# A change to a kernel

A Trainium2 kernel in raw Bass. Each change is traced through the code before it is run; then its result is given, and at the end why.

## The inputs

From the reference program:

~~~python
kernel_name = 'mk_cond_seq_d1_seqx_r2_18eb6f'
_drawn_inputs = setup_inputs
def setup_inputs(seed: int=0):
    np.random.seed(seed)
    _w = jnp.asarray
    def _rec_inputs():
        import jax
        import jax.numpy as jnp
        _rk = jax.random.key(seed)
        x = -0.0003929 + 0.9999 * jax.random.normal(jax.random.fold_in(_rk, 1), (8, 512, 512), jnp.float32)
        _lenS = 512 - jax.random.randint(jax.random.fold_in(_rk, 7), (8,), 0, max(1, 512 // 4) + 1, jnp.int32)
        _lenS2 = 512 - jax.random.randint(jax.random.fold_in(_rk, 8), (8,), 0, max(1, 512 // 4) + 1, jnp.int32)
        cond_256 = -0.0209273 + 1.04763 * jax.random.normal(jax.random.fold_in(_rk, 11), (8, 128), jnp.float32)
        return (x, cond_256)
    x, cond_256 = _rec_inputs()
    def _L0_cond_setup():
        import jax, jax.numpy as jnp
        import numpy as np
        EPS = 1e-06
        def act_quant(x):
            scale = 127.0 / jnp.clip(jnp.max(jnp.abs(x), axis=-1, keepdims=True), 1e-05, None)
            return jnp.clip(jnp.round(x * scale), -128.0, 127.0) / scale
        def weight_quant(w):
            scale = 1.0 / jnp.clip(jnp.mean(jnp.abs(w)), 1e-05, None)
            return jnp.clip(jnp.round(w * scale), -1.0, 1.0) / scale
        key = jax.random.key(seed)
        k0, k1, k2, k3, k4 = jax.random.split(key, 5)
        B, S, D, FF, C = (4, 2048, 512, 2048, 128)
        return {'x': jax.random.normal(k0, (B, S, D), jnp.float32), 'cond': jax.random.normal(k1, (B, C), jnp.float32), 'norm_w': jax.random.normal(k2, (D, C), jnp.float32) * 0.02, 'up_w': jax.random.normal(k3, (2 * FF, D), jnp.float32) * 0.02, 'down_w': jax.random.normal(k4, (D, FF), jnp.float32) * 0.02}
    _L0_cond_all = _L0_cond_setup()
    _L0_cond_in = {k: v for k, v in _L0_cond_all.items() if k in ('norm_w', 'up_w', 'down_w')}
    del _L0_cond_all
    return {'x': x, 'cond_256': cond_256, 'L0_cond_norm_w': _L0_cond_in['norm_w'], 'L0_cond_up_w': _L0_cond_in['up_w'], 'L0_cond_down_w': _L0_cond_in['down_w']}
def setup_inputs(seed=0):
    import zlib
    import numpy as np
    out = dict(_drawn_inputs(seed))
    spreads = {}
    factors = {}
    for name, (base, spread) in spreads.items():
        noise = np.random.default_rng([zlib.crc32(name.encode()), seed]).standard_normal(out[name].shape)
        drawn = base * np.exp(spread * noise) if base else spread * noise
        out[name] = jnp.asarray(drawn.astype(out[name].dtype))
    for name, factor in factors.items():
        out[name] = (out[name] * factor).astype(out[name].dtype)
    return out
~~~

## The kernel

This version passes the check below. Parts that the changes do not touch are left out, as marked.

~~~python
import concourse.bass as bass
from concourse import mybir
from contextlib import ExitStack
def gated_ffn_program(nc, x, cond, norm_w, up_w, down_w, out):
    F32, F16, I32 = mybir.dt.float32, mybir.dt.float16, mybir.dt.int32
    ALU, ACT, AX = mybir.AluOpType, mybir.ActivationFunctionType, mybir.AxisListType
    P = nc.NUM_PARTITIONS
    B, T, D = x.shape
    C = cond.shape[1]
    FF = down_w.shape[1]
    KT = D // P
    TT = T // P
    FT = FF // P
    VG = 2
    VC = 3
    LAST = B - 1
    BEFORE = LAST - 1
    H = T // 2
    KP = KT // 2
# ... lines 20 to 25 left out
    QMAX, QMIN, QEPS = 127.0, -128.0, 1e-5
    NA, NB = 7, 7
    A11, S1, S2, S4, A12, S3, A22 = range(NA)
# ... lines 29 to 34 stand in the diff
    MIX = 6
    X_CUTS = [(0, 3), (3, 4)]
    K_ORDER = [0, 2, 1, 3]
# ... lines 38 to 42 left out
    PAIR_ORDER = [(EARLY // 2 + i) % PAIRS for i in range(PAIRS)]
    QUANT_FROM = 2
    MAX_GROUPS = [(0, 2), (2, 4), (6, 3), (9, 3), (12, 3), (15, 1)]
    MAX_OPS = 2 * len(MAX_GROUPS) - 1
    MAX_AFTER = {s + n - 1: j for j, (s, n) in enumerate(MAX_GROUPS)}
    DOWN_AFTER = {10: 0, 12: 1, 13: 2, 14: 3}
    STAGED_AT = {0: 0, 1: 1, 3: 2, 5: 3}
    BY_TILE_FROM = 6
    WSTAGE = 3
    SQUARES_AT = {2: (0, 1), 3: (2, 3)}
    RMS_AT, REFINE_AT, NORMALISE_AT = 4, 5, 5
    XT_AT = {6: 0, 7: 1, 8: 2, 11: 3}
    XF_AT = {6: 0, 7: 1, 10: 2, 11: 3}
# ... lines 56 to 66 stand in the diff
    dw_v = down_w.rearrange("(k p) (a f) -> k a p f", p=P, a=2)
    SLOT = 2 * NA * KP * P
    scratch = nc.dram_tensor("w_scratch", (FT - KEPT, P, SLOT), F16, kind="Internal").ap()
    ctx = ExitStack()
    with ctx:
# ... lines 72 to 75 left out
        def sem(name):
            return ctx.enter_context(nc.semaphore(name))
# ... lines 78 to 85 left out
        xin = sb("xin", [P, TT, D], F32)
# ... lines 87 to 97 left out
        ones = sb("ones", [P, P], F32)
        c_w = sb("c_w", [P, FT * VG], F32)
        inv_w = sb("inv_w", [P, FT * VG], F32)
        c_all = sb("c_all", [P, B * FT * VC], F32)
        c_b = sb("c_b", [P, B], F32)
# ... lines 103 to 106 left out
        ss, ms, neg_half, r_pow, r_a, r_b, rstd, amax, amax_inv, qscale, dq = [
# ... lines 108 to 110 left out
        dwsum = sb("dwsum", [P, PIECES], F32)
# ... lines 112 to 121 left out
        nw = h[:, (FT - 1) * T:FT * T].rearrange("p (k c) -> p k c", k=KT)
# ... lines 123 to 125 left out
        def is_first(b):
            return isinstance(b, int) and b == 0
# ... lines 128 to 169 left out
        X = pb("X")
# ... lines 171 to 178 left out
        norm_w_loaded = sem("norm_w_loaded")
# ... lines 180 to 185 left out
        scl_ready = sem("scl_ready")
        x0_loaded = [sem(f"x0_loaded{t}") for t in range(TT)]
        x_loaded = sem("x_loaded")
        squares_ready = sem("squares_ready")
        ms_ready = sem("ms_ready")
# ... lines 191 to 196 stand in the diff
        xmix_steps = sem("xmix_steps")
        xhi_ready = sem("xhi_ready")
        xlo_ready = sem("xlo_ready")
        w_loaded = [sem(f"w_loaded{i}") for i in range(WSTAGE)]
        w_steps = sem("w_steps")
        w_scale_ready = sem("w_scale_ready")
        mix_steps = sem("mix_steps")
# ... lines 204 to 210 left out
        c_ready = sem("c_ready")
        dw_loaded = [sem(f"dw_loaded{i}") for i in range(2)]
        dw_sums = sem("dw_sums")
        dw_total_psum = sem("dw_total_psum")
# ... lines 215 to 256 left out
        def _(sp):
            def load_w(p):
                if p >= WSTAGE:
                    sp.wait_ge(mix_steps, MIX * (p - WSTAGE) + 2)
                sp.dma_start(wst[:, p % WSTAGE], up_v[p]).then_inc(w_loaded[p % WSTAGE], 16)
            def store_slot(s):
                sp.wait_ge(wlo0_ready, s + 1)
                sp.wait_ge(wlo_ready, (NC - 1) * (s + 1))
                sp.dma_start(scratch[s - KEPT], wslots[:, slot_of(s), :]).then_inc(w_stored[(s - KEPT) % RING], 16)
            def load_slot(b, s):
                sp.wait_ge(gate_psum, FT * b + (s - RING + 1 if s >= KEPT + RING else s - RING + 1 - KEPT))
                sp.dma_start(wslots[:, slot_of(s), :], scratch[s - KEPT]).then_inc(w_in[(s - KEPT) % RING], 16)
            def load_dw(i, n):
                k, a = divmod(i, 2)
                if n >= 2 and n < PIECES + 2:
                    sp.wait_ge(dw_sums, n - 1)
                elif n >= PIECES + 2:
                    sp.wait_ge(dw_rounded, n - PIECES - 1)
                sp.dma_start(dwb[:, i % 2, :], dw_v[k, a]).then_inc(dw_loaded[i % 2], 16)
            def load_x(b):
                sp.dma_start(xin[:, :, :], x_block(x_v, b)).then_inc(x_loaded, 16)
            def load_xres(b, t):
                sp.dma_start(xres[:, t % 2, :], x_tile(x_v, b, t)).then_inc(xres_loaded[t % 2], 16)
            def store_y(b, t):
                sp.wait_ge(y_done, TT * b + (t + 1))
                sp.dma_start(x_tile(out_v, b, t), ystage[:, t % 2, :]).then_inc(ystage_free[t % 2], 16)
            def batch(b, first=False, final=False):
                load_slot(b, 7)
                if not final:
                    sp.wait_ge(xT_psum, KT * b + KT)
# ... lines 287 to 299 left out
                if first:
                    load_dw(7, PIECES + 7)
                for s in range(10, 15):
                    load_slot(b, s)
                if final:
# ... lines 305 to 311 left out
                load_xres(b - 1, 3)
                load_slot(b + 1, 5)
# ... lines 314 to 324 stand in the diff
            load_dw(0, 0)
            load_dw(1, 1)
            for s in range(FT):
                if s + WSTAGE < FT:
                    load_w(s + WSTAGE)
                if s % 2 and s // 2 + 2 < PIECES:
# ... lines 331 to 342 stand in the diff
            batch(LAST, final=True)
            sp.wait_ge(xT_psum, KT * B)
            load_x(LAST)
            for t in range(TT):
                store_y(BEFORE, t)
                if t + 2 < TT:
                    load_xres(BEFORE, t + 2)
            for t in range(TT):
                sp.wait_ge(y_done, TT * LAST + t + 1)
                sp.dma_start(out_v[LAST, :, t, :], ytail[:, t, :]).then_inc(tail_stored, 16)
            for i in range(2):
                sp.wait_ge(ystage_free[i], 16 + 16 * LAST * TT // 2)
            sp.wait_ge(tail_stored, 16 * TT)
        @block.gpsimd
        def _(pool):
# ... lines 358 to 364 left out
            pool.tensor_scalar(minus16[:, :], ident[:, :], -1.0, 1.0, ALU.mult, ALU.mult).then_inc(consts_ready, 1)
            pool.tensor_copy(ident16[:, :], ident[:, :]).then_inc(consts_ready, 1)
            def rsqrt(b):
                pool.wait_ge(ms_ready, b + 1)
                pool.tensor_tensor(r_pow[:, :], ms[:, :], neg_half[:, :], ALU.pow).then_inc(pow_ready, 1)
            def w_mix(p):
# ... lines 371 to 375 left out
                pool.tensor_scalar(f[:, A21:A22 + 1, :].rearrange("p a n -> p (a n)"), wst[:, p % WSTAGE, 1, :],
                                   inv_w[:, VG * p + 1:VG * p + 2], 1.0, ALU.mult, ALU.mult).then_inc(mix_steps, 1)
                pool.tensor_scalar(f[:, A11:A12 + 1:A12 - A11, :],
                                   wst[:, p % WSTAGE, 0, :].rearrange("p (a n) -> p a n", a=2),
                                   inv_w[:, VG * p:VG * p + 1], 1.0, ALU.mult, ALU.mult).then_inc(mix_steps, 1)
                pool.wait_ge(mix_steps, done + 1)
                pool.tensor_tensor(f[:, S1, :], f[:, A21, :], f[:, A22, :], ALU.add).then_inc(mix_steps, 1)
                pool.wait_ge(mix_steps, done + 2)
                pool.tensor_tensor(f[:, S3, :], f[:, A11, :], f[:, A21, :], ALU.subtract).then_inc(mix_steps, 1)
                pool.wait_ge(mix_steps, done + 3)
                pool.tensor_tensor(f[:, S2, :], f[:, S1, :], f[:, A11, :], ALU.subtract).then_inc(mix_steps, 1)
                pool.wait_ge(mix_steps, done + 5)
                pool.tensor_tensor(f[:, S4, :], f[:, A12, :], f[:, S2, :], ALU.subtract).then_inc(mix_steps, 1)
# ... lines 389 to 394 left out
            def x_mix(b, kp):
                f = xf_of(b, kp).rearrange("p (a t) -> p a t", a=NB)
                done = 8 * b + 4 * kp
                pool.wait_ge(xf_ready, KT * b + (2 * kp + 2))
                pool.tensor_tensor(f[:, T3, :], f[:, B22, :], f[:, B12, :], ALU.subtract).then_inc(xmix_steps, 1)
                pool.tensor_tensor(f[:, T1, :], f[:, B12, :], f[:, B11, :], ALU.subtract).then_inc(xmix_steps, 1)
                pool.wait_ge(xmix_steps, done + 2)
                pool.tensor_tensor(f[:, T2, :], f[:, B22, :], f[:, T1, :], ALU.subtract).then_inc(xmix_steps, 1)
                pool.wait_ge(xmix_steps, done + 3)
                pool.tensor_tensor(f[:, T4, :], f[:, B21, :], f[:, T2, :], ALU.subtract).then_inc(xmix_steps, 1)
            def down_clip(i):
                pool.wait_ge(dw_loaded[i % 2], 16 * (PIECES // 2 + i // 2 + 1))
                pool.wait_ge(dw_scale_ready, 1)
                pool.tensor_scalar(dwb[:, i % 2, :], dwb[:, i % 2, :], sw[:, 0:1], MAGIC, ALU.mult, ALU.add)\
# ... lines 409 to 412 left out
            def batch(b, first=False, final=False):
                for s in range(FT):
                    gate_second(b if s else b - 1, (s - 1) % FT)
                    if not final:
                        if s == RMS_AT:
                            rsqrt(b + 1)
                        if s in XMIX_AT:
# ... lines 420 to 437 stand in the diff
            batch(LAST, final=True)
# ... lines 439 to 444 stand in the diff
                if not is_first(b):
                    act.wait_ge(x_loaded, 16 * b)
                    act.wait_ge(xlo_ready, 4 * b)
                for t in tiles:
                    if is_first(b):
                        act.wait_ge(x0_loaded[t], 16)
                    sq = act.activation(squared[:, t, :], xin[:, t, :], ACT.Square,
                                        accum_out=ss[:, t:t + 1])
                if TT - 1 in tiles:
                    sq.then_inc(squares_ready, 1)
            def x_out(b, j, bank=X):
                k = K_ORDER[j]
                act.wait_ge(xT_psum, KT * b + (j + 1))
                if not is_first(b):
                    act.wait_ge(xlo_ready, 4 * b + (2 if j >= 2 else 0))
                act.activation(xf_of(b, k % KP)[:, k // KP * T:(k // KP + 1) * T], bank[:, :], ACT.Copy,
                               scale=scl_of(b, k)).then_inc(xf_ready, 1)
            def x_high(b, kp, cut):
                blk, n = X_CUTS[cut]
                act.wait_ge(xmix_steps, 8 * b + (4 * kp + (4 if cut else 2)))
                act.activation(x_part(b, 0, kp, blk, n), xf_of(b, kp)[:, blk * H:(blk + n) * H], ACT.Copy)\
                    .then_inc(xhi_ready, 1)
            def w_high(p, c):
                blk, n = W_CHUNKS[c]
                at = NC * p + c
                act.wait_ge(wT_psum, at + 1)
                if p >= KEPT + RING and c == 0:
                    act.wait_ge(w_stored[(p - KEPT) % RING], 16 * ((p - KEPT) // RING))
                    act.wait_ge(gate_psum, p - RING + 1)
                act.activation(w_part(p, 0, blk, n), WB[at % 3][:, 0:n * KP * P], ACT.Copy).then_inc(whi_ready, 1)
            def w_low_first(p):
                blk, n = W_CHUNKS[0]
                act.wait_ge(wlo_psum, p + 1)
                act.activation(w_part(p, 1, blk, n), WB[NC * p % 3][:, 0:n * KP * P], ACT.Copy).then_inc(wlo0_ready, 1)
            def snap_u3(b, s):
                act.wait_ge(u3_psum, FT * b + (s + 1))
                act.activation(snapC[:, s % 2, 0:H], BA[s % 2][:, 0:H], ACT.Copy).then_inc(u3_snap, 1)
            def snap_p1(b, s):
                act.wait_ge(p1_psum, FT * b + (s + 1))
                at_least(act, val_ready, FT * b + (s - 1))
                act.activation(snapPU[:, s % 2, 0:H], BA[s % 2][:, 0:H], ACT.Copy).then_inc(p1_snap, 1)
            def snap_p5(b, s):
                act.wait_ge(p5_psum, FT * b + (s + 1))
                act.activation(snapC[:, s % 2, H:T], BB[s % 2][:, H:T], ACT.Copy).then_inc(p5_snap, 1)
            def snap_u2(b, s):
                act.wait_ge(u2_psum, FT * b + (s + 1))
                act.activation(snapPU[:, s % 2, H:T], BA[s % 2][:, 0:H], ACT.Copy).then_inc(u2_snap, 1)
            def gelu_first(b, s):
                act.wait_ge(gate_psum, FT * b + (s + 1))
                at_least(act, h_ready, FT * b + (s - 1))
                act.activation(g[:, s % 2, 0:H], BA[s % 2][:, 0:H], ACT.Gelu, scale=c_of(b, s, 1))\
                    .then_inc(gelu1_done, 1)
            def gelu_second(b, s):
                act.wait_ge(gate2_ready, FT * b + (s + 1))
                act.activation(g[:, s % 2, H:T], snapC[:, s % 2, 0:H], ACT.Gelu, scale=c_of(b, s, 2))\
                    .then_inc(gelu2_done, 1)
            def add_magic(i):
                pair = h_tiles(LAST, 2 * PAIR_ORDER[i], 2)
                act.wait_ge(qe_clipped, i + 1)
                act.activation(pair, pair, ACT.Copy, bias=MAGIC).then_inc(qe_magic, 1)
            def q_round(i):
# ... lines 506 to 518 stand in the diff
                    snap_u3(of, before)
                    snap_p1(b, s)
                    snap_p5(b, s)
                    gelu_first(of, before)
                    snap_u2(b, s)
# ... lines 524 to 543 stand in the diff
                    snap_u3(0, s - 1)
                snap_p1(0, s)
                snap_p5(0, s)
# ... lines 547 to 553 stand in the diff
                    w_low_first(s + 1)
                    w_high(s + 1, 1)
                if s > 0:
# ... lines 557 to 563 stand in the diff
                    act.activation(dwb[:, i % 2, :], dwb[:, i % 2, :], ACT.Abs, accum_out=dwsum[:, i:i + 1])\
# ... lines 565 to 571 stand in the diff
            batch(LAST, final=True)
            snap_u3(LAST, FT - 1)
            gelu_first(LAST, FT - 1)
            gelu_second(LAST, FT - 1)
# ... lines 576 to 579 left out
        def _(dve):
            def rms(b):
                dve.wait_ge(squares_ready, b + 1)
                dve.tensor_scalar(ms[:, :], ss[:, :], 1.0 / D, RMS_EPS, ALU.mult, ALU.add).then_inc(ms_ready, 1)
            def refine(b):
                dve.wait_ge(pow_ready, b + 1)
                dve.tensor_tensor(r_a[:, :], r_pow[:, :], r_pow[:, :], ALU.mult).then_inc(newton_steps, 1)
                dve.wait_ge(newton_steps, 3 * b + 1)
                dve.tensor_tensor(r_b[:, :], r_a[:, :], ms[:, :], ALU.mult).then_inc(newton_steps, 1)
                dve.wait_ge(newton_steps, 3 * b + 2)
                dve.tensor_scalar(r_a[:, :], r_b[:, :], -0.5, 1.5, ALU.mult, ALU.add).then_inc(newton_steps, 1)
                dve.wait_ge(newton_steps, 3 * b + 3)
# ... lines 592 to 598 stand in the diff
                dve.wait_ge(xf_ready, 2 * kp + 2)
                dve.tensor_tensor(f[:, T3, :], f[:, B22, :], f[:, B12, :], ALU.subtract).then_inc(xmix_steps, 1)
                dve.tensor_tensor(f[:, T1, :], f[:, B12, :], f[:, B11, :], ALU.subtract).then_inc(xmix_steps, 1)
                dve.wait_ge(xmix_steps, 4 * kp + 2)
                dve.tensor_tensor(f[:, T2, :], f[:, B22, :], f[:, T1, :], ALU.subtract).then_inc(xmix_steps, 1)
                dve.wait_ge(xmix_steps, 4 * kp + 3)
                dve.tensor_tensor(f[:, T4, :], f[:, B21, :], f[:, T2, :], ALU.subtract).then_inc(xmix_steps, 1)
            def x_low(b, kp, cut, nth):
                blk, n = X_CUTS[cut]
                dve.wait_ge(xhi_ready, 4 * b + nth)
                dve.tensor_tensor(x_part(b, 1, kp, blk, n), xf_of(b, kp)[:, blk * H:(blk + n) * H],
                                  x_part(b, 0, kp, blk, n), ALU.subtract).then_inc(xlo_ready, 1)
            def w_scale(p):
                pair = slice(VG * p, VG * p + VG)
                dve.wait_ge(w_loaded[p % WSTAGE], 16 * (p // WSTAGE + 1))
                dve.tensor_reduce(inv_w[:, pair], wst[:, p % WSTAGE, :, :], AX.X, ALU.max,
                                  apply_absolute_value=True).then_inc(w_steps, 1)
                dve.wait_ge(w_steps, 3 * p + 1)
                dve.tensor_scalar(c_w[:, pair], inv_w[:, pair], TINY, 1.0 / W_GAIN, ALU.max, ALU.mult)\
                   .then_inc(w_steps, 1)
                dve.wait_ge(w_steps, 3 * p + 2)
                dve.tensor_scalar(c_w[:, pair].bitcast(I32), c_w[:, pair].bitcast(I32), EXPONENT, None,
                                  ALU.bitwise_and).then_inc(w_steps, 1)
                dve.wait_ge(w_steps, 3 * p + 3)
                dve.reciprocal(inv_w[:, pair], c_w[:, pair]).then_inc(w_scale_ready, 1)
            def w_low(p, c):
                blk, n = W_CHUNKS[c]
                at = NC * p + c
# ... lines 627 to 636 stand in the diff
                dve.wait_ge(u2_snap, n)
                dve.tensor_tensor(h_tile(b, s), BB[s % 2][:, :], snapPU[:, s % 2, :], ALU.add).then_inc(val_ready, 1)
            def hidden(b, s):
# ... lines 640 to 642 left out
                dve.scalar_tensor_tensor(out=h_tile(b, s), in0=h_tile(b, s), scalar=c_of(b, s, 0), in1=g[:, s % 2, :],
                                         op0=ALU.mult, op1=ALU.mult).then_inc(h_ready, 1)
            def largest(b, s):
# ... lines 646 to 648 left out
                first, n = MAX_GROUPS[j]
# ... lines 650 to 659 left out
            def quant_scale(b):
# ... lines 661 to 668 left out
                dve.tensor_scalar(qscale[:, :], amax_inv[:, :], QMAX, None, ALU.mult).then_inc(qscale_ready, 1)
                dve.tensor_scalar(dq_of(b)[:, :], amax[:, :], mdq[:, 0:1], None, ALU.mult).then_inc(dq_ready, 1)
            def q_scale(b, i):
                pair = h_tiles(b, 2 * PAIR_ORDER[i], 2)
# ... lines 673 to 682 left out
            def qe_clip(i):
                pair = h_tiles(LAST, 2 * PAIR_ORDER[i], 2)
                dve.wait_ge(q_scaled, PAIRS * LAST + (i + 1))
                dve.tensor_scalar(pair, pair, QMAX, QMIN, ALU.min, ALU.max).then_inc(qe_clipped, 1)
# ... lines 687 to 690 left out
            def y_out(b, t, bank, res, stage):
                dve.wait_ge(dq_ready, b + 1)
                dve.wait_ge(y_psum, TT * b + (t + 1))
                dve.scalar_tensor_tensor(out=stage, in0=bank[:, :], scalar=dq_of(b)[:, t:t + 1], in1=res,
                                         op0=ALU.mult, op1=ALU.add).then_inc(y_done, 1)
            def staged_out(b, t):
                use = 32 * b + 16 * (t // 2 + 1)
                dve.wait_ge(xres_loaded[t % 2], use)
                dve.wait_ge(ystage_free[t % 2], use)
                y_out(b, t, Y[t % 2], xres[:, t % 2, :], ystage[:, t % 2, :])
            def down_mean():
                dve.wait_ge(dw_total_psum, 1)
                dve.tensor_reduce(dwmean[:, :], X[:, 0:PIECES], AX.X, ALU.add).then_inc(dw_steps, 1)
                dve.wait_ge(dw_steps, 1)
                dve.tensor_scalar(dwmean[:, :], dwmean[:, :], 1.0 / (D * FF), QEPS, ALU.mult, ALU.max)\
                   .then_inc(dw_steps, 1)
                dve.wait_ge(dw_steps, 2)
                dve.reciprocal(sw[:, :], dwmean[:, :]).then_inc(dw_scale_ready, 1)
                dve.tensor_scalar(mdq[:, :], dwmean[:, :], 1.0 / QMAX, None, ALU.mult).then_inc(dw_steps, 1)
            def down_round(i):
                dve.wait_ge(dw_clipped, i + 1)
                at_least(dve, dT_psum, i - 1)
# ... lines 713 to 720 stand in the diff
                            dve.wait_ge(dw_steps, 3)
                    if not final:
                        if s == RMS_AT:
                            rms(b + 1)
                        if s == REFINE_AT:
                            refine(b + 1)
# ... lines 727 to 758 stand in the diff
            dve.tensor_scalar(c_b[:, :].bitcast(I32), c_b[:, :].bitcast(I32), EXPONENT, None, ALU.bitwise_and)\
               .then_inc(scl_steps, 1)
            dve.wait_ge(scl_steps, 5)
            dve.reciprocal(inv_b[:, :], c_b[:, :]).then_inc(scl_steps, 1)
# ... lines 763 to 796 stand in the diff
                    largest(0, s - 1)
# ... lines 798 to 811 stand in the diff
            hidden(LAST, FT - 1)
            largest(LAST, FT - 1)
            quant_scale(LAST)
            for i in range(PAIRS + 1):
                if i < PAIRS:
                    q_scale(LAST, i)
                if i in STAGED_AT:
                    staged_out(BEFORE, STAGED_AT[i])
# ... lines 820 to 823 left out
            dve.wait_ge(x_loaded, 16 * B)
            for t in range(TT):
                y_out(LAST, t, LASTY[t], xin[:, t, :], ytail[:, t, :])
        @block.tensor
        def _(pe):
# ... lines 829 to 835 stand in the diff
                    tr = pe.transpose(bank[:, t * P:(t + 1) * P], xin[:, t, k * P:(k + 1) * P], ident[:, :])
                tr.then_inc(xT_psum, 1)
            def low_done(at):
                p, c = divmod(at, NC)
# ... lines 840 to 843 left out
            def subtract_high(p):
                blk, n = W_CHUNKS[0]
                pe.wait_ge(whi_ready, NC * p + 1)
                pe.matmul(WB[NC * p % 3][:, 0:n * KP * P], minus16[:, :], w_part(p, 0, blk, n), start=False, stop=True,
                          skip_group_check=True).then_inc(wlo_psum, 1)
            def transpose_w(p, c):
# ... lines 850 to 855 stand in the diff
                for a in range(n):
                    for kp in range(KP):
                        tr = pe.matmul(WB[at % 3][:, (a * KP + kp) * P:(a * KP + kp + 1) * P],
                                       wf(p)[:, blk + a, kp * P:(kp + 1) * P], ident[:, :], is_transpose=True,
                                       start=(a == 0 and kp == 0), stop=(a == n - 1 and kp == KP - 1),
                                       skip_group_check=True)
                tr.then_inc(wT_psum, 1)
            def transpose_dw(i):
                pe.wait_ge(dw_rounded, i + 1)
                at_least(pe, dT_ready, i - 1)
                for j in range(PAIRS):
                    tr = pe.transpose(Y[i % 2][:, :].bitcast(F16)[:, j * P:(j + 1) * P],
                                      tern[:, i % 2, j * P:(j + 1) * P], ident16[:, :])
                tr.then_inc(dT_psum, 1)
# ... lines 870 to 902 left out
            def transpose_max(b):
                pe.wait_ge(max_ready, MAX_OPS * b + MAX_OPS)
                pe.wait_ge(xf_ready, KT * b + KT)
                if not is_final(b):
                    pe.wait_ge(xf_ready, KT * b + 2 * KT)
# ... lines 908 to 915 left out
            def down(b, t, bank, steps, first, last):
                of = q_end if is_final(b) else q
                for s in steps:
                    mm = pe.matmul(bank[:, :], of[:, s * T + t * P:s * T + (t + 1) * P], dT[:, s, :],
                                   start=(s == first), stop=(s == last))
                if last in steps:
                    mm.then_inc(y_psum, 1)
            def down_tile(b, t, steps=range(FT)):
                if 0 in steps:
                    pe.wait_ge(q_ready, PAIRS * b + PAIRS)
                    if t >= 2:
                        pe.wait_ge(y_done, TT * b + (t - 1))
                down(b, t, Y[t % 2], steps, 0, FT - 1)
            def batch(b, first=False, final=False):
                pe.wait_ge(xlo_ready, 4 * b + 4)
                for s in range(FT):
                    of, before = (b, s - 1) if s else (b - 1, FT - 1)
# ... lines 933 to 942 stand in the diff
                        if first:
                            pe.wait_ge(dw_steps, 1)
                        transpose_max(b - 1)
# ... lines 946 to 962 stand in the diff
                pe.transpose(BB[0][:, k * P:(k + 1) * P], nw[:, k, :], ident[:, :])
            pe.wait_ge(cond_loaded, 16)
            pe.transpose(BA[0][:, 0:B], cnd, ident[0:B, 0:B]).then_inc(condT_psum, 1)
            pe.wait_ge(condT_ready, 1)
            for k in range(KT):
                mm = pe.matmul(BB[1][:, k * B:(k + 1) * B], nwT[:, k, :], cndT, start=True, stop=True)
            mm.then_inc(scl_psum, 1)
            pe.wait_ge(scl_steps, 2)
# ... lines 971 to 981 stand in the diff
                    pe.wait_ge(xlo_ready, KP)
                p1(0, s)
# ... lines 984 to 989 stand in the diff
                    pe.wait_ge(xlo_ready, 2 * KP)
                p6(0, s)
                if s + 1 < FT:
# ... lines 993 to 1000 stand in the diff
                p7(0, s)
                if s + 1 < FT:
                    transpose_w(s + 1, 3)
            batch(1, first=True)
            with pe.Fori(2, LAST) as b:
                batch(b)
            batch(LAST, final=True)
            down_tile(BEFORE, 0, range(0, FT // 2))
            p4(LAST, FT - 1)
            down_tile(BEFORE, 0, range(FT // 2, FT))
            down_tile(BEFORE, 1, range(0, FT // 2))
            transpose_max(LAST)
# ... lines 1013 to 1049 left out
~~~

## The check

Each version is built for the chip and then run in the instruction-level simulator with its race detector on. The run must end, and the outputs must be finite and agree with the reference within bounds. A version can fail by a data race, a semaphore race, a deadlock, NaN or inf, wrong values, a read of memory that it has not written, or a refusal by the build. The simulator fills memory that was never written with NaN and refuses most reads of bytes that still belong to an earlier tile. The race detector takes semaphore waits and drains, with what follows from them, as order. Queue order serves between TensorE's matmuls and transposes, except in the row-tile case below; on another engine it does not order a compute instruction's write after an earlier compute instruction's read, whatever the distance. It also counts as data races, when nothing orders them, two engines on one PSUM bank and 32-partition quadrant, reads included; two matmuls from different row tiles of one tiling mode into one bank and quadrant; and two Pool instructions in which different Q7 cores both read or both write the same 16 partitions, the cores being counted from each operand's start partition. A wait on an engine's compute instruction covers its earlier compute instructions. Most reads of SBUF or PSUM bytes last written under another tensor's name are refused, padding included.

## Change 1, to the kernel above

~~~diff
--- before.py
+++ after.py
@@ -29,6 +29,9 @@
     A21 = S3
     B11, T1, B21, B22, T2, T3, T4 = range(NB)
     B12 = T1
+    C_AT = {1: (3, 2), 3: (5, 2), 5: (7, 2), 7: (9, 2), 9: (11, 2), 12: (13, 3)}
+    C_OPS = 1 + len(C_AT)
+    C_OP_OF = [1 if p < 3 else 1 + next(i + 1 for i, (q, n) in enumerate(C_AT.values()) if p < q + n) for p in range(FT)]
     W_CHUNKS = [(0, 2), (2, 2), (4, 2), (6, 1)]
     NC = len(W_CHUNKS)
     CHUNK_OF = {A11: 0, S1: 0, S2: 1, S4: 1, A12: 2, S3: 2, A22: 3}
@@ -56,11 +59,20 @@
     XMIX_AT = {8: 0, 12: 1}
     XHI_AT = {8: 0, 9: 1, 12: 2, 13: 3}
     XLO_AT = {9: 0, 10: 1, 13: 2, 14: 3}
+    SQUARES_AT_0 = {1: (0, 1), 2: (2, 3)}
+    RMS_AT_0, REFINE_AT_0, NORMALISE_AT_0 = 3, 4, 4
+    XT_AT_0 = {5: 0, 6: 1, 7: 2, 11: 3}
+    XF_AT_0 = {5: 0, 6: 1, 10: 2, 11: 3}
+    XMIX_AT_0 = {7: 0, 12: 1}
+    XHI_AT_0 = {8: 0, 9: 1, 13: 2, 14: 3}
+    XLO_AT_0 = {8: 0, 9: 1, 13: 2, 14: 3}
     PIECES = 2 * KT
     PC = FF // 2
     DW_SUM = {2 * i: i for i in range(PIECES)}
-    DW_CLIP = {1 + i: i for i in range(PIECES)}
-    DW_TERN = {2 + i: i for i in range(PIECES)}
+    DW_CLIP = {s: i for i, s in enumerate((0, 1, 2, 4, 5, 7, 8, 9))}
+    DW_TERN = {s + 1: i for s, i in DW_CLIP.items()}
+    DW_T = {s + 2: i for s, i in DW_CLIP.items()}
+    DOWN_AFTER_1 = {12: 0, 13: 1, 14: 2, 15: 3}
     x_v = x.rearrange("b (t p) d -> b p t d", p=P)
     out_v = out.rearrange("b (t p) d -> b p t d", p=P)
     up_v = up_w.rearrange("(v s p) d -> s p v d", v=VG, p=P)
@@ -191,6 +203,7 @@
         pow_ready = sem("pow_ready")
         newton_steps = sem("newton_steps")
         rstd_ready = sem("rstd_ready")
+        xn0_ready = sem("xn0_ready")
         xn_ready = sem("xn_ready")
         xT_psum = sem("xT_psum")
         xf_ready = sem("xf_ready")
@@ -314,11 +327,9 @@
                 store_y(b - 1, 2)
                 load_slot(b + 1, 6)
                 store_y(b - 1, 3)
-            sp.dma_start(nw, norm_w.rearrange("(k p) c -> p k c", p=P)).then_inc(norm_w_loaded, 16)
-            load_w(0)
             for t in range(TT):
                 sp.dma_start(xin[:, t, :], x_tile(x_v, 0, t)).then_inc(x0_loaded[t], 16)
-            for p in range(1, WSTAGE):
+            for p in range(WSTAGE):
                 load_w(p)
             sp.wait_ge(xT_psum, KT)
             load_x(1)
@@ -331,12 +342,12 @@
                     load_dw(s // 2 + 2, s // 2 + 2)
                 if s >= KEPT:
                     store_slot(s)
+            load_dw(0, PIECES)
+            load_dw(1, PIECES + 1)
             for i in range(RING):
                 sp.wait_ge(w_stored[i], 16 * LOADS)
             for s in range(4, 7):
                 load_slot(1, s)
-            load_dw(0, PIECES)
-            load_dw(1, PIECES + 1)
             batch(1, first=True)
             with sp.Fori(2, LAST) as b:
                 batch(b)
@@ -420,18 +431,18 @@
                             x_mix(b + 1, XMIX_AT[s])
                     if first and s in DW_CLIP:
                         down_clip(DW_CLIP[s])
+            rsqrt(0)
             w_mix(0)
-            rsqrt(0)
             w_mix(1)
             for s in range(FT):
                 if s > 0:
                     gate_second(0, s - 1)
+                if s == RMS_AT_0:
+                    rsqrt(1)
+                if s in XMIX_AT_0:
+                    x_mix(1, XMIX_AT_0[s])
                 if s + 2 < FT:
                     w_mix(s + 2)
-                if s == RMS_AT:
-                    rsqrt(1)
-                if s in XMIX_AT:
-                    x_mix(1, XMIX_AT[s])
             batch(1, first=True)
             with pool.Fori(2, LAST) as b:
                 batch(b)
@@ -439,6 +450,7 @@
             gate_second(LAST, FT - 1)
         @block.scalar
         def _(act):
+            act.dma_start(nw, norm_w.rearrange("(k p) c -> p k c", p=P)).then_inc(norm_w_loaded, 16)
             act.dma_start(cnd, cond).then_inc(cond_loaded, 16)
             act.preload_act_table(ACT.Gelu)
             def squares(b, tiles=range(TT)):
@@ -506,13 +518,17 @@
                 act.wait_ge(qe_magic, (i + 1) // 2)
                 act.activation(q_of(LAST, i), h_tiles(LAST, 2 * PAIR_ORDER[i], 2), ACT.Copy, bias=-MAGIC)\
                     .then_inc(qe_ready_act, 1)
-            def x_ahead(b, s):
-                if s in SQUARES_AT:
-                    squares(b, SQUARES_AT[s])
-                if s in XF_AT:
-                    x_out(b, XF_AT[s])
-                if s in XHI_AT:
-                    x_high(b, *divmod(XHI_AT[s], 2))
+            def normalise(b):
+                act.wait_ge(rstd_ready, b + 1)
+                for t in range(TT):
+                    act.activation(xin[:, t, :], xin[:, t, :], ACT.Copy, scale=rstd[:, t:t + 1]).then_inc(xn_ready, 1)
+            def x_ahead(b, s, squares_at=SQUARES_AT, xf_at=XF_AT, xhi_at=XHI_AT):
+                if s in squares_at:
+                    squares(b, squares_at[s])
+                if s in xf_at:
+                    x_out(b, xf_at[s])
+                if s in xhi_at:
+                    x_high(b, *divmod(xhi_at[s], 2))
             def batch(b, first=False, final=False):
                 for s in range(FT):
                     of, before = (b, s - 1) if s else (b - 1, FT - 1)
@@ -524,20 +540,25 @@
                     gelu_second(of, before)
                     if not final:
                         x_ahead(b + 1, s)
-                    if first and s in DW_TERN:
-                        i = DW_TERN[s]
+                    if first and s in DW_T:
+                        i = DW_T[s]
                         act.wait_ge(dT_psum, i + 1)
                         act.activation(*dw_out(i), ACT.Copy).then_inc(dT_ready, 1)
             squares(0)
-            for c in range(3):
-                w_high(0, c)
-            w_low_first(0)
+            act.wait_ge(rstd_ready, 1)
+            for t in range(2, TT):
+                act.activation(xin[:, t, :], xin[:, t, :], ACT.Copy, scale=rstd[:, t:t + 1]).then_inc(xn0_ready, 1)
             act.wait_ge(scl_ready, 1)
             for j in range(KT):
                 x_out(0, j, X0[j])
-            for cut in range(2):
-                for kp in range(KP):
-                    x_high(0, kp, cut)
+            x_high(0, 0, 0)
+            w_high(0, 0)
+            x_high(0, 1, 0)
+            w_low_first(0)
+            w_high(0, 1)
+            x_high(0, 0, 1)
+            x_high(0, 1, 1)
+            w_high(0, 2)
             w_high(0, 3)
             for s in range(FT):
                 if s > 0:
@@ -547,7 +568,7 @@
                 if s + 1 < FT:
                     w_high(s + 1, 0)
                 if s > 0:
-                    act.wait_ge(c_ready, s)
+                    act.wait_ge(c_ready, C_OP_OF[s - 1])
                     gelu_first(0, s - 1)
                 snap_u2(0, s)
                 if s + 1 < FT:
@@ -557,7 +578,9 @@
                     gelu_second(0, s - 1)
                 if s + 1 < FT:
                     w_high(s + 1, 2)
-                x_ahead(1, s)
+                if s == NORMALISE_AT_0:
+                    normalise(1)
+                x_ahead(1, s, SQUARES_AT_0, XF_AT_0, XHI_AT_0)
                 if s in DW_SUM:
                     i = DW_SUM[s]
                     act.wait_ge(dw_loaded[i % 2], 16 * (i // 2 + 1))
@@ -565,7 +588,7 @@
                         .then_inc(dw_sums, 1)
                 if s + 1 < FT:
                     w_high(s + 1, 3)
-            act.wait_ge(c_ready, FT + VC)
+            act.wait_ge(c_ready, C_OPS + VC)
             batch(1, first=True)
             with act.Fori(2, LAST) as b:
                 batch(b)
@@ -592,7 +615,7 @@
                 dve.tensor_tensor(rstd[:, :], r_pow[:, :], r_a[:, :], ALU.mult).then_inc(rstd_ready, 1)
             def normalise(b):
                 dve.wait_ge(rstd_ready, b + 1)
-                for t in range(TT):
+                for t in range(2 if is_first(b) else TT):
                     dve.tensor_scalar(xin[:, t, :], xin[:, t, :], rstd[:, t:t + 1], None, ALU.mult).then_inc(xn_ready, 1)
             def x_mix_first(kp):
                 f = xf_of(0, kp).rearrange("p (a t) -> p a t", a=NB)
@@ -627,10 +650,16 @@
                 dve.wait_ge(whi_ready, at + 1)
                 dve.tensor_tensor(w_part(p, 1, blk, n), WB[at % 3][:, 0:n * KP * P], w_part(p, 0, blk, n), ALU.subtract)\
                     .then_inc(wlo_ready, 1)
-            def c_first(p):
-                pair = slice(VG * p, VG * p + VG)
-                dve.tensor_scalar(c_all[:, VC * p:VC * p + VG], c_w[:, pair], c_b[:, 0:1], None, ALU.mult)\
-                   .then_inc(c_ready, 1)
+            def c_first(p, n):
+                dve.tensor_tensor(c_all[:, VC * p:VC * (p + n)].rearrange("p (n v) -> p n v", v=VC)[:, :, 0:VG],
+                                  c_w[:, VG * p:VG * (p + n)].rearrange("p (n v) -> p n v", v=VG),
+                                  c_b[:, 0:1].unsqueeze(2).to_broadcast([P, n, VG]), ALU.mult).then_inc(c_ready, 1)
+            def c_later():
+                c_rest = c_all[:, FT * VC:B * FT * VC].rearrange("p (b n v) -> p b n v", b=LAST, v=VC)
+                for v, of in enumerate((0, 1, 1)):
+                    dve.tensor_tensor(c_rest[:, :, :, v],
+                                      c_w[:, of:FT * VG:VG].unsqueeze(1).to_broadcast([P, LAST, FT]),
+                                      c_b[:, 1:B].unsqueeze(2).to_broadcast([P, LAST, FT]), ALU.mult).then_inc(c_ready, 1)
             def value(b, s):
                 n = FT * b + (s + 1)
                 dve.wait_ge(val_psum, n)
@@ -713,8 +742,6 @@
                 dve.tensor_scalar(tern[:, i % 2, :], dwb[:, i % 2, :], MAGIC, None, ALU.subtract).then_inc(dw_rounded, 1)
             def batch(b, first=False, final=False):
                 for s in range(FT):
-                    if first and s == 0:
-                        down_mean()
                     if s == 1:
                         quant_scale(b - 1)
                         if first:
@@ -727,32 +754,35 @@
                             normalise(b + 1)
                         if s in XLO_AT:
                             x_low(b + 1, *divmod(XLO_AT[s], 2), XLO_AT[s] + 1)
-                    if first and s in DW_TERN:
-                        down_round(DW_TERN[s])
                     if 0 <= s - QUANT_FROM < PAIRS:
                         q_scale(b - 1, s - QUANT_FROM)
                         q_round(b - 1, s - QUANT_FROM)
                         q_clip(b - 1, s - QUANT_FROM)
-                    if not final and s - 1 in DOWN_AFTER:
-                        staged_out(b - 1, DOWN_AFTER[s - 1])
+                    down_after = DOWN_AFTER_1 if first else DOWN_AFTER
+                    if not final and s - 1 in down_after:
+                        staged_out(b - 1, down_after[s - 1])
                     of, before = (b, s - 1) if s else (b - 1, FT - 1)
                     hidden(of, before)
                     value(b, s)
                     largest(of, before)
+                    if first and s in DW_TERN:
+                        down_round(DW_TERN[s])
             for i in range(2):
                 dve.memset(dq[:, i:i + 1], 0.0).then_inc(ystage_free[i], 16)
             dve.wait_ge(condT_psum, 1)
             dve.tensor_copy(nwT, BB[0][:, :].rearrange("p (k c) -> p k c", k=KT))
             dve.tensor_copy(cndT, BA[0][:, 0:B]).then_inc(condT_ready, 1)
-            w_scale(0)
+            rms(0)
             dve.wait_ge(scl_psum, 1)
             dve.tensor_scalar(scl[:, :], BB[1][:, 0:KT * B], 1.0, None, ALU.add).then_inc(scl_steps, 1)
             dve.wait_ge(scl_steps, 1)
             dve.tensor_reduce(bmax[:, :], scl[:, :].rearrange("p (k b) -> p b k", b=B), AX.X, ALU.max,
                               apply_absolute_value=True).then_inc(scl_steps, 1)
+            refine(0)
+            normalise(0)
             dve.wait_ge(bmaxT_psum, 1)
             dve.tensor_reduce(brow[:, :], BA[1][0:B, 0:P], AX.X, ALU.max).then_inc(scl_steps, 1)
-            rms(0)
+            w_scale(0)
             dve.wait_ge(bmax_psum, 1)
             dve.tensor_scalar(c_b[:, :], BA[0][:, 0:B], TINY, 1.0 / H_GAIN, ALU.max, ALU.mult).then_inc(scl_steps, 1)
             dve.wait_ge(scl_steps, 4)
@@ -763,34 +793,34 @@
             dve.wait_ge(scl_steps, 6)
             dve.tensor_tensor(scl[:, :].rearrange("p (k b) -> p k b", b=B), scl[:, :].rearrange("p (k b) -> p k b", b=B),
                               inv_b[:, :].unsqueeze(1).to_broadcast([P, KT, B]), ALU.mult).then_inc(scl_ready, 1)
-            refine(0)
-            normalise(0)
-            w_scale(1)
-            for c in range(1, 3):
-                w_low(0, c)
-            dve.wait_ge(scl_ready, 1)
-            c_first(0)
             for kp in range(KP):
                 x_mix_first(kp)
-            for cut in range(2):
-                for kp in range(KP):
-                    x_low(0, kp, cut, KP * cut + kp + 1)
+            w_scale(1)
+            x_low(0, 0, 0, 1)
+            x_low(0, 1, 0, 2)
+            w_low(0, 1)
+            x_low(0, 0, 1, 3)
+            x_low(0, 1, 1, 4)
+            w_low(0, 2)
+            w_scale(2)
+            c_first(0, 3)
             w_low(0, 3)
-            w_scale(2)
             for s in range(FT):
                 if s > 0:
                     value(0, s - 1)
-                    if s + 2 < FT:
-                        w_scale(s + 2)
-                if s == RMS_AT:
+                if s + 3 < FT:
+                    w_scale(s + 3)
+                if s == RMS_AT_0:
                     rms(1)
-                if s == REFINE_AT:
+                if s == REFINE_AT_0:
                     refine(1)
-                    normalise(1)
-                if s in XLO_AT:
-                    x_low(1, *divmod(XLO_AT[s], 2), XLO_AT[s] + 1)
+                if s - 1 in XLO_AT_0:
+                    x_low(1, *divmod(XLO_AT_0[s - 1], 2), XLO_AT_0[s - 1] + 1)
+                if s == FT - 2:
+                    c_later()
+                if s in C_AT:
+                    c_first(*C_AT[s])
                 if s + 1 < FT:
-                    c_first(s + 1)
                     w_low(s + 1, 1)
                 if s > 0:
                     hidden(0, s - 1)
@@ -798,14 +828,10 @@
                 if s + 1 < FT:
                     w_low(s + 1, 2)
                     w_low(s + 1, 3)
+            down_mean()
             value(0, FT - 1)
-            c_rest = c_all[:, FT * VC:B * FT * VC].rearrange("p (b n v) -> p b n v", b=LAST, v=VC)
-            for v, of in enumerate((0, 1, 1)):
-                dve.tensor_tensor(c_rest[:, :, :, v],
-                                  c_w[:, of:FT * VG:VG].unsqueeze(1).to_broadcast([P, LAST, FT]),
-                                  c_b[:, 1:B].unsqueeze(2).to_broadcast([P, LAST, FT]), ALU.mult).then_inc(c_ready, 1)
-            dve.wait_ge(c_ready, FT + VC)
             batch(1, first=True)
+            staged_out(0, TT - 1)
             with dve.Fori(2, LAST) as b:
                 batch(b)
             batch(LAST, final=True)
@@ -829,7 +855,9 @@
             def transpose_x(b, j, bank=X):
                 k = K_ORDER[j]
                 if j == 0:
-                    pe.wait_ge(xn_ready, TT * b + TT)
+                    pe.wait_ge(xn_ready, TT * b + 2)
+                    if is_first(b):
+                        pe.wait_ge(xn0_ready, 2)
                 if not is_first(b):
                     pe.wait_ge(xf_ready, KT * b + j)
                 for t in range(TT):
@@ -850,6 +878,8 @@
                 blk, n = W_CHUNKS[c]
                 at = NC * p + c
                 if c == 0:
+                    pe.wait_ge(mix_steps, MIX * p + 3)
+                elif c == 1:
                     pe.wait_ge(mix_steps, MIX * (p + 1))
                 if at >= 3:
                     low_done(at - 3)
@@ -933,10 +963,6 @@
                     if s >= KEPT:
                         pe.wait_ge(w_in[(s - KEPT) % RING], b * (16 * LOADS) + 16 * ((s - KEPT) // RING + 1 - LOADS))
                     p1(b, s)
-                    if first and s == 0:
-                        pe.wait_ge(dw_sums, PIECES)
-                        pe.wait_ge(xf_ready, 2 * KT)
-                        pe.matmul(X[:, 0:PIECES], ones[:, :], dwsum[:, :], start=True, stop=True).then_inc(dw_total_psum, 1)
                     p5(b, s)
                     p4(of, before)
                     if s == 1:
@@ -946,17 +972,18 @@
                     p6(b, s)
                     if not final and s in XT_AT:
                         transpose_x(b + 1, XT_AT[s])
-                    if first and s in DW_TERN:
-                        transpose_dw(DW_TERN[s])
+                    if first and s in DW_T:
+                        transpose_dw(DW_T[s])
                     p3(b, s)
                     p2(b, s)
                     if s == 1:
                         spread_scale(b - 1)
                     p7(b, s)
-                    if not final and s in DOWN_AFTER:
-                        if first and s == min(DOWN_AFTER):
+                    down_after = DOWN_AFTER_1 if first else DOWN_AFTER
+                    if not final and s in down_after:
+                        if first and down_after[s] == 0:
                             pe.wait_ge(dT_ready, PIECES)
-                        down_tile(b - 1, DOWN_AFTER[s])
+                        down_tile(b - 1, down_after[s])
             pe.wait_ge(consts_ready, 2)
             pe.wait_ge(norm_w_loaded, 16)
             for k in range(KT):
@@ -971,11 +998,12 @@
             pe.transpose(BA[1][0:B, 0:P], bmax[:, :], ident[:, :]).then_inc(bmaxT_psum, 1)
             pe.wait_ge(scl_steps, 3)
             pe.transpose(BA[0][:, 0:B], brow[:, :].to_broadcast([B, P]), ident[0:B, 0:B]).then_inc(bmax_psum, 1)
-            for c in range(3):
-                transpose_w(0, c)
-            subtract_high(0)
             for j in range(KT):
                 transpose_x(0, j, X0[j])
+            transpose_w(0, 0)
+            transpose_w(0, 1)
+            subtract_high(0)
+            transpose_w(0, 2)
             transpose_w(0, 3)
             for s in range(FT):
                 if s == 0:
@@ -984,6 +1012,10 @@
                 p5(0, s)
                 if s + 1 < FT:
                     transpose_w(s + 1, 0)
+                else:
+                    pe.wait_ge(dw_sums, PIECES)
+                    pe.wait_ge(xf_ready, 2 * KT)
+                    pe.matmul(X[:, 0:PIECES], ones[:, :], dwsum[:, :], start=True, stop=True).then_inc(dw_total_psum, 1)
                 if s > 0:
                     p4(0, s - 1)
                 if s == 0:
@@ -993,8 +1025,8 @@
                     subtract_high(s + 1)
                     transpose_w(s + 1, 1)
                 p3(0, s)
-                if s in XT_AT:
-                    transpose_x(1, XT_AT[s])
+                if s in XT_AT_0:
+                    transpose_x(1, XT_AT_0[s])
                 p2(0, s)
                 if s + 1 < FT:
                     transpose_w(s + 1, 2)
~~~

### Trace

1. Hunks in order.
- Tables `C_AT`, `C_OPS`, `C_OP_OF`, the `_AT_0` tables, `DW_CLIP`/`DW_TERN`/`DW_T`, `DOWN_AFTER_1`; new semaphore `xn0_ready`.
- SP: `nw` load leaves this queue; x tiles load first; `load_dw(0, PIECES)` and its fellow move ahead of the `w_stored` waits.
- Pool: `rsqrt(0)` before `w_mix(0)`; `rsqrt(1)` and `x_mix` before `w_mix(s + 2)`.
- ACT: `nw` DMA, tiles 2 and 3 of batch 0 and all of batch 1 normalised, prologue interleaved, `c_ready` counts, `dT` copies at `DW_T`.
- DVE: grouped `c_first`, `c_later` at s=14, `w_scale` three ahead, `normalise(0)` early, `down_mean` at the end of batch 0, `down_round` last, extra `staged_out(0, 3)`; two waits removed (`scl_ready`, `c_ready`).
- PE: `xn_ready`/`xn0_ready` waits, chunk 0 at `MIX * p + 3`, `transpose_x(0)` before `transpose_w(0)`, `dwsum` matmul at s=15, down tiles one table later.

2. Counts of `xn_ready`. DVE gives 2 in batch 0 (`range(2 if is_first(b) else TT)`), ACT gives 4 for batch 1 (total 6), DVE 4 per later batch. PE waits `TT * b + 2`: 2, 6, 10. `xn0_ready` gives 2. Can DVE's increments for batch 2 meet the wait for 6? `rms(2)` waits `squares_ready` 3, issued by ACT after its batch-1 normalise, so they cannot.

3. ACT writing `xin` after `squares` read it: the chain is squares_ready, `rms`, `rsqrt`, `refine`, `act.wait_ge(rstd_ready, ...)`. Queue order is not relied on. Overwriting `rstd` in `refine(1)` comes after `squares_ready` 2, which follows ACT's reads; DVE's own reads are covered through xn_ready, xT_psum, x_loaded and squares.

4. C groups. `c_first(0, 3)`, then (3,2),(5,2),(7,2),(9,2),(11,2),(13,3): 3 to 15 covered, 7 ops. Is `c_w` there? s=1 has `w_scale(4)` just before, needing p up to 4; s=9 has 12; s=12 has 15. `w_scale` waits `w_steps` 3p+3 before its reciprocal, so `c_w` has landed. `C_OP_OF[3]`=2, `[5]`=3, `[13]`=7; ACT's s=4, 6 and 14 need ops issued at DVE s=1, 3 and 12. `c_later` raises 7 to 10 = `C_OPS + VC`. Shapes [P, n, 2] agree on all three operands.

5. Removed `dve.wait_ge(c_ready, FT + VC)`: does `hidden` read `c_all` unordered on its own engine? Its `g` operand comes from ACT, which waited for `c_ready` 10 before `batch(1)`. The wait inside `hidden` is left out, but `g` needs one. Removed `scl_ready` wait: `c_first` reads `c_b`, whose last write was waited for with `scl_steps` 5.

6. `transpose_w(p, 0)` at `MIX * p + 3`. Pool steps are copy A21..A22, copy A11/A12, S1, S3, S2, S4. Chunk 0 is A11 and S1, complete at 3. Chunk 1 onward waits for 6.

7. Prologue order. PE: x transposes, W chunks 0 and 1, `subtract_high(0)` (whi 1), chunk 2, chunk 3 (low of chunk 0). ACT: `x_high(0,0,0)` (xmix 2), `w_high(0,0)`, `x_high(0,1,0)` (xmix 6), `w_low_first(0)`, `w_high(0,1)`. DVE does both `x_mix_first` before any `x_low`; nth 1 to 4 matches ACT's order. No cycle. `refine(0)` needs `pow_ready` 1, now raised on Pool ahead of `w_mix(0)`, and `rms(0)` precedes it.

8. PSUM in the prologue. `c_b` is computed from `BA[0][:, 0:B]` after `normalise(0)`, whereas formerly it preceded it. PE's `transpose_x(0, j, X0[j])` waits only for `xn_ready` and `xn0_ready`, so nothing orders it after that DVE read (`scl_steps` 4). Does `X0` hold `BA[0]`? Its definition is left out. The old order used WB[0..2] just before, and five other banks remain, X, BA and BB, so `X0` may or may not avoid `BA[0]`. The other reads are closed: `BB[0]` by condT_ready, `BB[1]` by scl_steps 2, `BA[1]` by `pe.wait_ge(scl_steps, 3)`. This stays open.

9. Batch 0 loop. x_out(1,j) at s=5,6,10,11 against transposes at 5,6,7,11: transpose j=2 needs xf 6 (ACT s=6); j=3 needs 7 (ACT s=10). x_out j=2 needs xlo 6, from DVE s=9 and s=10, itself needing xhi 6 from ACT s=9. x_mix at Pool 7 needs xf 6, at 12 needs 8. `w_scale(s + 3)` needs `load_w(s + 3)`, mix 6s+2, Pool iteration s-2; SP first passes `store_slot(s - 1)`, wlo 3s, from DVE iteration s-2. No cycle.

10. `dwsum` matmul at PE s=15: dw_sums 8 comes at ACT s=14, xf 8 at s=11. `down_mean` waits `dw_total_psum`; `transpose_max` keeps `dw_steps` 1 for bank X. `load_dw(0, 8)` waits dw_sums 7, the last reader of that buffer.

11. Batch 1: clips 0,1,2,4,5,7,8,9, rounds one later, transposes two later. Piece 7: clip at Pool 9 needs load 7, which needs dw_rounded 6, DVE s=8; round at 10, PE and ACT at 11, and `pe.wait_ge(dT_ready, PIECES)` at s=12. `dw_steps` 3 is reached before `batch(1)`.

12. Down tiles at 12..15: staged at DVE 13, 14, 15 and after the batch. t=2 needs y_done 1 (DVE 13), t=3 needs 2 (DVE 14). SP's last `store_y(0, 3)` needs y_done 4, issued before DVE enters its loop. The `dq` rewrite by `quant_scale(1)` follows `max_ready`, raised after that staged read.

13. `nw` on ACT keeps `norm_w_loaded` at 16, and ACT may issue DMAs. `c_later` writes only beyond `FT * VC`, which batch 0 does not read.

14. Weighing. Every printed count and chain closes. The riskiest access is the x transpose into `X0` against the `BA[0]` read of `c_b`; if `X0` contains `BA[0]`, a data race is the first failure. No printed line shows that it does, so a pass is the forecast, with that race as the main alternative.

Verdict before the run: it passes the check (chance of passing: 62 in 100).

### Result

The version passed the check.

## Why change 1 passed

A near version read memory that it had not written, or went out of bounds:

~~~text
RuntimeError: Attempt to read data for sbuf tensor c_w (id: 24) accessed memory that's partially uninitialized
~~~

From that version to this one:

~~~diff
--- before.py
+++ after.py
@@ -30,5 +30,5 @@
     B11, T1, B21, B22, T2, T3, T4 = range(NB)
     B12 = T1
-    C_AT = {1: (3, 2), 3: (5, 2), 5: (7, 2), 7: (9, 2), 9: (11, 2), 11: (13, 3)}
+    C_AT = {1: (3, 2), 3: (5, 2), 5: (7, 2), 7: (9, 2), 9: (11, 2), 12: (13, 3)}
     C_OPS = 1 + len(C_AT)
     C_OP_OF = [1 if p < 3 else 1 + next(i + 1 for i, (q, n) in enumerate(C_AT.values()) if p < q + n) for p in range(FT)]
~~~

`c_first(p, n)` reads `c_w` columns `VG * p` up to `VG * (p + n)`, so every tile of its group must already be scaled. In DVE's loop `w_scale(s + 3)` is issued just before, so at iteration s tiles 0 to s+3 are written. The groups of `C_AT` end at 4, 6, 8, 10, 12 and 15 and run at s = 1, 3, 5, 7, 9 and 12, where the last scaled tiles are 4, 6, 8, 10, 12 and 15. There is no slack anywhere. The entry `12: (13, 3)` holds the last group back until `w_scale(15)` has run, and the wait for `w_steps` at `3 * p + 3` inside `w_scale` orders the final write of `c_w` ahead of what follows.

The near version had `11: (13, 3)`. At s = 11 only tiles up to 14 are scaled, while the group reads 13, 14 and 15; tile 15's two columns are unwritten. That is the message's "c_w ... partially uninitialized".

The rule that decides it is that a read like `c_first`'s must follow the write of every byte it covers; the loop indices come from the code and the refusal from the message. ACT is still served in time: its wait at s = 14 needs `C_OP_OF[13]`, which is 7, the operation issued at DVE s = 12.

On a chip. No chip run of this version is shown, and a pass in the simulator leaves that open.

The trace in hindsight. The forecast was right. Step 4 decided it: it checked groups against `w_scale`, including "s=12 has 15", the exact margin the near version lost. Step 14 ranked the x transposes into `X0` as riskiest instead of this zero-slack table. Step 8's doubt rested on the left-out definition of `X0`; the pass shows no race was found there. Step 5 leaned on waits inside `hidden`, and step 12 on `quant_scale` and `dq_of`, which are partly left out.

To carry over. When per-tile operations are merged into groups read at fixed loop iterations, compare each group's last tile with the last tile its producer has written at that iteration, the larger final group above all.
